# A change to a kernel

A Trainium2 kernel in raw Bass. Each change is traced through the code before it is run; then its result is given, and at the end why.

## The inputs

From the reference program:

~~~python
kernel_name = 'mk_prb_d4_jaxref_r8_2caa55'
~~~

The reference program's inputs, by name, type and shape:

~~~text
L0_attn_x: float32 [1, 2048, 128]
L0_attn_ln_g: float32 [128]
L0_attn_ln_b: float32 [128]
L0_attn_W_in: float32 [128, 512]
L0_attn_conv_w: float32 [256, 4]
L0_attn_conv_b: float32 [256]
L0_attn_W_x: float32 [256, 40]
L0_attn_W_dt: float32 [8, 256]
L0_attn_b_dt: float32 [256]
L0_attn_A_log: float32 [256, 16]
L0_attn_Dskip: float32 [256]
L0_attn_W_out: float32 [256, 128]
L0_ffn_w_gate: float32 [352, 128]
L0_ffn_w_up: float32 [352, 128]
L0_ffn_w_down: float32 [128, 352]
L1_attn_Wq: float32 [128, 128]
L1_attn_bq: float32 [128]
L1_attn_Wk: float32 [128, 128]
L1_attn_bk: float32 [128]
L1_attn_Wv: float32 [128, 128]
L1_attn_bv: float32 [128]
L1_attn_Wa: float32 [128, 1]
L1_attn_ba: float32 [1]
L1_attn_Wb: float32 [128, 1]
L1_attn_bb: float32 [1]
L1_attn_Wg: float32 [128, 128]
L1_attn_bg: float32 [128]
L1_attn_Wo: float32 [128, 128]
L1_attn_bo: float32 [128]
L1_ffn_router_w: float32 [8, 128]
L1_ffn_W1: float32 [8, 128, 512]
L1_ffn_b1: float32 [8, 512]
L1_ffn_W2: float32 [8, 512, 128]
L1_ffn_b2: float32 [8, 128]
L2_attn_Wq: float32 [128, 128]
L2_attn_bq: float32 [128]
L2_attn_Wk: float32 [128, 128]
L2_attn_bk: float32 [128]
L2_attn_Wv: float32 [128, 128]
L2_attn_bv: float32 [128]
L2_ffn_w_gate: int32 [384, 128]
L2_ffn_w_up: int32 [384, 128]
L2_ffn_w_down: int32 [128, 384]
L3_attn_Wq: float32 [128, 128]
L3_attn_bq: float32 [128]
L3_attn_Wk: float32 [128, 128]
L3_attn_bk: float32 [128]
L3_attn_Wv: float32 [128, 128]
L3_attn_bv: float32 [128]
L3_attn_Wo: float32 [128, 128]
L3_attn_bo: float32 [128]
L3_attn_m: float32 [16]
L3_ffn_w_gate: int32 [384, 128]
L3_ffn_w_up: int32 [384, 128]
L3_ffn_w_down: int32 [128, 384]
~~~

## The kernel

This version passes the check below. Parts that the changes do not touch are left out, as marked.

~~~python
import numpy as np
import concourse.bass as bass
from concourse import mybir
# ... lines 4 to 9 stand in the diff
ACT = mybir.ActivationFunctionType
AX = mybir.AxisListType
P = 128
T = 2048
TILES = T // P
BLK = 512
NBLK = T // BLK
TPB = BLK // P
LN_EPS = 1e-5
class Phase:
# ... lines 20 to 27 left out
    def sb(self, name, shape, dt=F32):
        return self.stack.enter_context(self.nc.sbuf_tensor(f"{self.name}_{name}", shape, dt))
    def sem(self, name):
        handle = self.nc.alloc_semaphore(f"{self.name}_{name}")
        Phase.semaphores.append(handle)
        return handle
# ... lines 34 to 39 left out
def blk(b):
    return bass.ts(b, BLK)
# ... lines 42 to 47 stand in the diff
        self.raw = ph.sb("raw", [P, len(layers), 3, HT, P], I32)
        self.wf = ph.sb("wf", [P, len(layers), 3, HT, P])
        self.loaded, self.cast, self.turned, self.copied = (ph.sem(n) for n in ("w_loaded", "w_cast", "w_turned", "w_copied"))
    def sync(self, sp):
        for n, layer in enumerate(self.layers):
            for i, w in enumerate(("w_gate", "w_up")):
                sp.dma_start(self.raw[:, n, i, :, :], self.W[f"L{layer}_ffn_{w}"].rearrange("(f p) d -> p f d", p=P)).then_inc(self.loaded, 16)
            sp.dma_start(self.raw[:, n, 2, :, :], self.W[f"L{layer}_ffn_w_down"].rearrange("p (f d) -> p f d", f=HT)).then_inc(self.loaded, 16)
    def scalar_cast(self, act):
        act.wait_ge(self.loaded, 48 * len(self.layers))
        self.nc.scalar.activation(self.wf[:, :, :, :, :], self.raw[:, :, :, :, :], ACT.Copy).then_inc(self.cast, 1)
    def tensor(self, pe, n):
        pe.wait_ge(self.cast, 1)
        if n >= len(self.banks):
            pe.wait_ge(self.copied, n - len(self.banks) + 1)
        for f in range(HT):
            last = self.nc.tensor.transpose(self.banks[n % len(self.banks)][:, bass.ts(f, P)], self.wf[:, n // 3, n % 3, f, :], self.S.ident[:, :])
        last.then_inc(self.turned, 1)
    def scalar(self, act, n):
# ... lines 67 to 73 stand in the diff
FT0 = 3
Q16 = 16
# ... lines 76 to 79 left out
def fp4_scale(nc, dve, src, tmp, steps, ready, n):
    amax, scale, inv, a, c = tmp
    wide = lambda v: v.unsqueeze(2).broadcast_to(list(src.shape))
    for i, make in enumerate((
            lambda: nc.vector.tensor_reduce(amax, src, AX.X, ALU.max, apply_absolute_value=True),
            lambda: nc.vector.tensor_scalar(scale, amax, 1.0 / 6.0, 1e-12, ALU.mult, ALU.max),
            lambda: nc.vector.reciprocal(inv, scale),
# ... lines 87 to 91 left out
def fp4_round(nc, pool, tmp, steps, ready, n):
    amax, scale, inv, a, c = tmp
    nc.gpsimd.tensor_tensor(a, a, c, ALU.add).then_inc(steps, 1)
    pool.wait_ge(steps, 2 * n + 1)
    nc.gpsimd.tensor_tensor(a, a, c, ALU.subtract).then_inc(steps, 1)
    pool.wait_ge(steps, 2 * n + 2)
    nc.gpsimd.tensor_tensor(a, a, scale.unsqueeze(2).broadcast_to(list(a.shape)), ALU.mult).then_inc(ready, 1)
def layer0_phases(nc, S, W):
    with Phase(nc, "l0") as big:
# ... lines 101 to 118 left out
        wdT = big.sb("wdT", [P, FT0, P])
# ... lines 120 to 126 left out
        zeroed, ln_loaded, cw_loaded, win_loaded, proj_loaded, ffn_loaded, rest_loaded = (
            big.sem(n) for n in ("zeroed", "ln_loaded", "cw_loaded", "win_loaded", "proj_loaded", "ffn_loaded", "rest_loaded"))
# ... lines 129 to 131 left out
        KIND = "DPDPTTPTTTPTTPTT" + (NBLK - 2) * "PTTPTTPTDTPTTPTT" + "PTTPTTPTDTPTTTTT"
# ... lines 133 to 136 left out
        with Phase(nc, "l0s") as ph:
            W2 = JT * BLK
# ... lines 139 to 142 left out
            b_all = ph.sb("b_all", [P, HRING * BLK + 16])
            c_wide = [v[:, 2 + at:2 + at + 2 * BLK].rearrange("p (s t) -> p s t", s=2)
                      for v in (c_rest, S.XF) for at in (0, 2 * BLK)]
            b_wide = [b_all[:, 2 + i * BLK:2 + (i + 1) * BLK] for i in range(HRING)]
# ... lines 147 to 156 left out
            xc = [ring[:, (RING + 2) * W2 + i * BLK:(RING + 2) * W2 + (i + 1) * BLK].rearrange("p (n q) -> p n q", q=Q16) for i in range(2)]
# ... lines 158 to 165 left out
            (stats_ready, moments_ready, sd_ready, norm_steps, v2_ready, sd2_ready, gains_ready, normed, normed2, turned, xm_ready,
             cw_wide, wins_ready) = (
                ph.sem(n) for n in ("stats_ready", "moments_ready", "sd_ready", "norm_steps", "v2_ready", "sd2_ready", "gains_ready", "normed",
                                    "normed2", "turned", "xm_ready", "cw_wide", "wins_ready"))
            (x_steps, x_scaled, x_round, xq_ready, w_steps, w_scaled, w_round, wq_ready, w_turned, w_copied) = (
                ph.sem(n) for n in ("x_steps", "x_scaled", "x_round", "xq_ready", "w_steps", "w_scaled", "w_round", "wq_ready", "w_turned", "w_copied"))
            (u_done, u_ready, z_done, z_ready, dbc_done, dbc_ready, dt_done, abs_ready, max_ready, ex_ready, q_ready, ln_ready, series, softened,
             dt_ready, dtu_ready, expd, negA_ready, diagD_ready) = (
                ph.sem(n) for n in ("u_done", "u_ready", "z_done", "z_ready", "dbc_done", "dbc_ready", "dt_done", "abs_ready", "max_ready",
                                    "ex_ready", "q_ready", "ln_ready", "series", "softened", "dt_ready", "dtu_ready", "expd", "negA_ready", "diagD_ready"))
            bc_stored = [ph.sem(f"bc_stored{b}") for b in range(NBLK)]
            decay = lambda n, j: S.bank[2 * (n % 2) + j]
            bank_b, bank_t, bank_y = S.bank[4], S.bank[5], S.bank[6:8]
            b_spread, bu_dve, bu_pool, decay_ready, h_ready, carried, hc_ready, y_added, gated = (
                ph.sem(n) for n in ("b_spread", "bu_dve", "bu_pool", "decay_ready", "h_ready", "carried", "hc_ready", "y_added", "gated"))
            last_ready, b_turned, b_kept, dtu_turned, dtu_kept, dtu_late, weighted, bu_turned = (
                ph.sem(n) for n in ("last_ready", "b_turned", "b_kept", "dtu_turned", "dtu_kept", "dtu_late", "weighted", "bu_turned"))
            b_loaded = [ph.sem(f"b_loaded{i}") for i in range(HRING)]
            c_loaded = [ph.sem(f"c_loaded{i}") for i in range(HRING)]
            block_of = lambda n: blk(n // DS)
            wide = lambda c: c.unsqueeze(1).broadcast_to([P, JT, BLK])
            with ph.block() as block:
                @block.sync
                def _(sp):
# ... lines 190 to 192 left out
                    def fetch(p):
# ... lines 194 to 198 left out
                        sp.dma_start(c_wide[at], bc_rows[s:s + 2, block_of(2 * p)].unsqueeze(0).broadcast_to([P, 2, BLK])).then_inc(c_loaded[at], 16)
                        for n in (2 * p, 2 * p + 1):
                            if KIND[n] == "P":
# ... lines 202 to 204 left out
                                sp.dma_start(b_wide[i % HRING], bc_rows[n % DS:n % DS + 1, block_of(n)].broadcast_to([P, BLK])).then_inc(b_loaded[i % HRING], 16)
# ... lines 206 to 383 left out
                def _(act):
# ... lines 385 to 396 left out
                    def mixer_in(b):
# ... lines 398 to 400 left out
                        nc.scalar.activation(XM[:, DC - 1 + b * BLK:DC - 1 + (b + 1) * BLK], S.bank[5][:, :], ACT.Identity,
                                             bias=b_col, scale=g_col).then_inc(xm_ready, 1)
                    def silu_u(b, j):
# ... lines 404 to 406 left out
                        nc.scalar.activation(UC[:, j, blk(b)], S.bank[j][:, :], ACT.Silu, bias=conv_b[j]).then_inc(u_ready, 1)
# ... lines 408 to 437 left out
                    def forget(n, j):
# ... lines 439 to 446 left out
                        dst = kept[number(n) % 2][:, j, :] if KIND[n] == "T" else decay(n, j)[:, :]
# ... lines 448 to 458 left out
                    def weight(n):
# ... lines 460 to 464 left out
                        for k in range(TPB):
                            last = nc.scalar.activation(buT[i % 2][:, k, :], dtuT[:, k, :], ACT.Identity,
                                                        scale=bT[:, n // DS * TPB + k, DR + n % DS:DR + n % DS + 1])
# ... lines 468 to 757 left out
        with Phase(nc, "l0f") as ph:
            UT = 2
            NU, UW, SETS = TILES // UT, UT * P, 3
            NQ = FF0 // Q16
            amax, scale, inv = ([ph.sb(f"{n}{i}", [P, UT, NQ]) for i in range(SETS)] for n in ("am", "sc", "in"))
            ha, hc_ = ([ph.sb(f"{n}{i}", [P, UT, NQ, Q16]) for i in range(SETS)] for n in ("ha", "hc"))
            xqT = DT[:, 0, :]
            sg = [ph.sb(f"sg{i}", [P, FF0]) for i in range(2 * UT)]
# ... lines 766 to 780 left out
            up_bank = lambda t: S.bank[2 + t % 4]
# ... lines 782 to 786 left out
            with ph.block() as block:
# ... lines 788 to 839 left out
                def _(pe):
# ... lines 841 to 857 left out
                    def turn(u):
# ... lines 859 to 862 left out
                        for f in range(FT0):
# ... lines 864 to 866 left out
                            dst = bank_co if f == 2 else bank_ab
# ... lines 868 to 939 left out
KVC = 2 * P + 2 + 8
NE, FFE = 8, 512
FE = FFE // P
# ... lines 943 to 952 left out
MIX_AT, TURN_AT, UNIT_AT = (5, 9, 13), (11, 15), (12, 14)
# ... lines 954 to 971 left out
def layer1_phases(nc, S, W):
    with Phase(nc, "l1") as big:
        KVA = big.sb("KVA", [P, CH, KVC])
        E = Experts(nc, S, big)
        col = lambda w: w.rearrange("(p a) -> p a", a=1)
        row = lambda w: w.rearrange("(a p) -> a p", a=1)
        with Phase(nc, "l1at") as att:
# ... lines 979 to 994 left out
            with Phase(nc, "l1m") as ph:
# ... lines 996 to 1002 left out
                hid = [piece(FE * BLK).rearrange("p (f c) -> p f c", f=FE) for i in range(2)]
# ... lines 1004 to 1019 left out
                wt, bwide = (prep[:, at:at + KVC] for at in (10 * BLK, 10 * BLK + KVC))
# ... lines 1021 to 1033 left out
                before = ph.sb("before", [P, P])
# ... lines 1035 to 1042 left out
                xcols = lambda b: S.XF[:, S.XPAD + b * BLK:S.XPAD + (b + 1) * BLK]
# ... lines 1044 to 1064 left out
                with ph.block() as block:
# ... lines 1066 to 1317 left out
                    def _(act):
# ... lines 1319 to 1329 left out
                        def decay(q):
# ... lines 1331 to 1333 left out
                            nc.scalar.activation(KT[q % 2], S.bank[0][:, :], ACT.Copy).then_inc(kt_ready, 1)
                            nc.scalar.activation(KBT[q % 2], S.bank[1][:, :], ACT.Copy).then_inc(kt_ready, 1)
# ... lines 1336 to 1342 left out
                            nc.scalar.activation(DEC[:, quads(q), :], DEC[:, quads(q), :], ACT.Exp, scale=-1.0).then_inc(dec_exp, 1)
# ... lines 1344 to 1347 left out
                        def copy_x(b):
                            act.wait_ge(x_turned, b + 1)
                            nc.scalar.activation(xcols(b), S.bank[4 + b % 2][:, :], ACT.Copy).then_inc(xf_ready, 1)
# ... lines 1351 to 1363 left out
                        for b in range(NBLK):
                            act.wait_ge(gate_done, b + 1)
# ... lines 1366 to 1371 left out
                        nc.scalar.activation(S.fade[:, :], S.msig[:, :], ACT.Exp, scale=-float(np.log(T))).then_inc(fade_ready, 1)
                        nc.scalar.activation(ab2[:, :, :], KVA[:, :, 2 * P:2 * P + 2], ACT.Abs).then_inc(ab_ready, 1)
                        act.wait_ge(ab_ready, 1)
                        nc.scalar.activation(ey2[:, :, :], ab2[:, :, :], ACT.Exp, scale=-1.0).then_inc(ey_ready, 1)
# ... lines 1376 to 1380 left out
                        nc.scalar.activation(probT[0:CH, :], bank_pt[0:CH, 0:P], ACT.Copy).then_inc(probT_ready, 1)
# ... lines 1382 to 1390 left out
                        for b in range(NBLK):
                            act.wait_ge(pr_done, b + 1)
                            nc.scalar.activation(prow[:, blk(b)], S.bank[b][:, :], ACT.Copy).then_inc(prow_ready, 1)
# ... lines 1394 to 1396 left out
                        nc.scalar.activation(rn[:, :], lss[:, :], ACT.Exp, scale=-0.5).then_inc(rn_ready, 1)
# ... lines 1398 to 1407 left out
                        nc.scalar.activation(gT[0:CH, :], bank_gt[0:CH, 0:P], ACT.Copy).then_inc(gT_ready, 1)
                        nc.scalar.activation(kdf[:, :], dif[:, :], ACT.Exp).then_inc(e_ready, 1)
                        scale_rows(1)
                        for j in range(CH):
# ... lines 1412 to 1417 left out
                            if 8 <= j < 12:
                                for t in range((j - 8) * TPB, (j - 7) * TPB):
                                    nc.scalar.activation(V[:, t, :], V[:, t, :], ACT.Copy, scale=beta[:, t:t + 1]).then_inc(v_ready, 1)
                        act.wait_ge(ranked, CH)
                        act.wait_ge(bg_ready, 1)
                        for t in range(CH):
                            last = nc.scalar.activation(KBG[:, t, :], K[:, t, :], ACT.Copy, scale=bg[:, t:t + 1])
                        last.then_inc(kbg_ready, 1)
                        for l in range(LEVELS):
                            for q in range(NBLK):
                                act.wait_ge(y_done, l * NBLK + q + 1)
                                nc.scalar.activation(flat(Y[:, q, :, :]), S.bank[2 * q][:, :], ACT.Copy).then_inc(y_ready, 1)
                        for q in range(NBLK):
                            act.wait_ge(w_done, q + 1)
                            nc.scalar.activation(flat(NWT[:, quads(q), :]), S.bank[2 * q + 1][:, :], ACT.Copy, scale=-1.0).then_inc(w_ready, 1)
                    @block.vector
                    def _(dve):
# ... lines 1435 to 1486 left out
                        for h in range(2):
# ... lines 1488 to 1500 left out
                            if h == 0:
# ... lines 1502 to 1504 left out
                                nc.vector.tensor_copy(bwide, S.bank[6][:, 0:KVC]).then_inc(bwide_ready, 1)
# ... lines 1506 to 1514 left out
                        for t in range(CH):
                            dve.wait_ge(kv_done, t + 1)
                            nc.vector.tensor_tensor(KVA[:, t, :], S.bank[t % 4][:, 0:KVC], bwide, ALU.add).then_inc(biased, 1)
                        dve.wait_ge(biased, CH)
                        step(nc.vector.tensor_reduce(mx[:, :], LG, AX.X, ALU.max))
                        nc.vector.tensor_tensor(sh, LG, eight(mx[:, :]), ALU.subtract).then_inc(sh_ready, 1)
# ... lines 1521 to 1540 left out
                        nc.vector.tensor_tensor(la2[:, :, :], mn2[:, :, :], ln2[:, :, :], ALU.subtract).then_inc(la_ready, 1)
# ... lines 1542 to 1544 left out
                        nc.vector.tensor_tensor(dif[:, :], bank_g[:, CH:2 * CH], g[:, :], ALU.subtract).then_inc(dif_ready, 1)
# ... lines 1546 to 1548 left out
                        for j in range(CH):
                            compare(j)
                            if j in (0, 11, 15):
                                zero.vector_out(dve, (0, 11, 15).index(j))
# ... lines 1553 to 1570 left out
                        for l in range(LEVELS):
                            for q in range(NBLK):
                                dve.wait_ge(z_done, l * NBLK + q + 1)
                                if l < LEVELS - 1:
                                    nc.vector.tensor_tensor(flat(TD[:, quads(q), :]), flat(TD[:, quads(q), :]), S.bank[2 * q + 1][:, :], ALU.subtract).then_inc(t_new, 1)
                                nc.vector.tensor_tensor(flat(TT[:, quads(q), :]), flat(TT[:, quads(q), :]), S.bank[2 * q][:, :],
                                                        ALU.subtract).then_inc(t_new, 1 if l < LEVELS - 1 else 2)
            clear_semaphores(nc, lasting)
            with Phase(nc, "l1s") as ph:
# ... lines 1580 to 1583 left out
                UT = [ph.sb(f"UT{i}", [P, P]) for i in range(2)]
# ... lines 1585 to 1598 left out
                hid = [work[:, i * HT * BLK:(i + 1) * HT * BLK].rearrange("p (f c) -> p f c", f=HT) for i in range(2)]
                wall = E.wall[:, :, :, :].rearrange("p e i f -> p (e i f)")
                at = 0
                def piece(n):
# ... lines 1603 to 1611 stand in the diff
                qk = [qk0, flat(KD[:, :, :])[:, 0:2 * BLK].rearrange("p (k d) -> p k d", k=TPB)]
                kvT, m2, heads, ss, nrm, rn3 = (KD[:, 8 + i, :] for i in range(6))
                qhT = QT
                qT = [piece(GW * QW) for i in range(2)]
                kT = [piece(GW * QW + 2 * REACH) for i in range(2)]
                v = [piece(GW * P).rearrange("p (j d) -> p j d", d=P) for i in range(2)]
# ... lines 1618 to 1623 stand in the diff
                (x_turned, xg_act, xg_dve, h_done, h_act, h_dve, y_done, ys_ready) = (
                    ph.sem(n) for n in ("x_turned", "xg_act", "xg_dve", "h_done", "h_act", "h_dve", "y_done", "ys_ready"))
                identb_made, qg_ready = (ph.sem(n) for n in ("identb_made", "qg_ready"))
                gathered = [ph.sem(f"gathered{b}") for b in range(NBLK)]
# ... lines 1628 to 1633 stand in the diff
                                        "ex_ready", "tot_ready", "rtot_ready", "pr_ready", "pr_turned", "pT_ready", "lo_done", "lo_ready"))
                gate_done, up_done, silu_done, hid_done, down_done, stored = (
                    ph.sem(n) for n in ("gate_done", "up_done", "silu_done", "hid_done", "down_done", "stored"))
                (late_loaded, heads_made, qkv_done, biased, squared, summed, rooted, clipped, rn_ready, unit, bo_added, q_turned, qhT_ready, kv_done,
                 kvT_ready, m2_done, m2_ready, o3_done, finished, written) = (
                    ph.sem(n) for n in ("late_loaded", "heads_made", "qkv_done", "biased", "squared", "summed", "rooted", "clipped", "rn_ready", "unit",
                                        "bo_added", "q_turned", "qhT_ready", "kv_done", "kvT_ready", "m2_done", "m2_ready", "o3_done", "finished", "written"))
                GX = -(-SLOTS // BLK)
                wide = lambda q: min(BLK, SLOTS - q * BLK)
# ... lines 1643 to 1646 left out
                NF = 2 * NBLK * HT
                gate_bank = [S.bank[i] for i in (6, 6, 2, 0, 2)] + [S.bank[0] for n in range(5, NF)]
                up_bank = [S.bank[i] for i in (7, 7, 3, 1, 7)] + [S.bank[1 + (n + 1) % 2] for n in range(5, NF)]
                out_bank, bank_t, bank_kv = S.bank[3], S.bank[4:6], S.bank[6]
                weights = lambda b: S.ffn[2 + b // NBLK]
                rows = lambda b: slice(b % NBLK * TPB, (b % NBLK + 1) * TPB)
                tokens = lambda b: range(b % NBLK * TPB, (b % NBLK + 1) * TPB)
                xcols = lambda b: S.XF[:, S.XPAD + b % NBLK * BLK:S.XPAD + (b % NBLK + 1) * BLK]
                with ph.block() as block:
                    @block.sync
                    def _(sp):
# ... lines 1658 to 1667 left out
                        for i, n in enumerate("qkv"):
                            sp.dma_start(wqkv3[:, i, :], W["L3_attn_W" + n]).then_inc(late_loaded, 16)
                            sp.dma_start(bwide[:, bass.ts(i, P)], row(W["L3_attn_b" + n]).broadcast_to([P, P])).then_inc(late_loaded, 16)
                        sp.dma_start(wo3[:, :], W["L3_attn_Wo"]).then_inc(late_loaded, 16)
                        sp.dma_start(bow[:, :], row(W["L3_attn_bo"]).broadcast_to([P, P])).then_inc(late_loaded, 16)
# ... lines 1673 to 1677 left out
                    def _(pool):
                        def fetch(b):
                            for t in range(b * TPB, (b + 1) * TPB):
                                nc.gpsimd.indirect_dma_start(out=S.XNT[:, t, :], out_offset=None, in_=S.gy,
                                                             in_offset=bass.IndirectOffsetOnAxis(ap=S.slot[:, t:t + 1], axis=0)).then_inc(gathered[b], 16)
# ... lines 1683 to 1688 stand in the diff
                            pool.wait_ge(root_steps, b + 1)
                            nc.gpsimd.tensor_tensor(rstd[:, rows(b)], var[:, rows(b)], power[:, :], ALU.pow).then_inc(rstd_ready, 1)
# ... lines 1691 to 1704 left out
                        root(1)
# ... lines 1706 to 1713 stand in the diff
                        def scale(b):
# ... lines 1715 to 1725 left out
                        for n, (base, cm, st) in enumerate(((0, 1, -HD), (HD - 1, -1, HD))):
                            pool.wait_ge(heads_made, n + 1)
# ... lines 1728 to 1742 stand in the diff
                    def _(pe):
# ... lines 1744 to 1814 left out
                        def mixed(b):
# ... lines 1816 to 1821 left out
                            elif b == 2:
                                pe.wait_ge(hid_done, 1)
                            else:
                                pe.wait_ge(silu_done, 2)
# ... lines 1826 to 1828 left out
                        def turn(b):
# ... lines 1830 to 1832 left out
                            elif b == 1:
                                pe.wait_ge(hid_done, 2)
                            else:
                                pe.wait_ge(xf_ready, b)
                            if b == NBLK:
                                pe.wait_ge(hid_done, HT + 2)
# ... lines 1839 to 1841 left out
                        def project(g):
                            q0, nw = GROUPS[g][0], len(GROUPS[g])
                            nq, k0 = nw * QW, S.XPAD + GROUPS[g][0] - REACH
                            pe.wait_ge(xf_ready, min(g + 1, NBLK))
                            if g == 0:
# ... lines 1847 to 1849 left out
                                pe.wait_ge(silu_done, HT)
# ... lines 1851 to 1861 left out
                        def scores(g):
                            nw = len(GROUPS[g])
                            bank = bank_s[g % 2]
                            if g == 0:
                                pe.wait_ge(identb_made, 1)
                                pe.wait_ge(hid_done, HT)
# ... lines 1868 to 1900 left out
                                last = nc.tensor.matmul(bank_o[:, bass.ts(j, QW)], v[g % 2][:, j, :], pT[:, bass.ts(j, QW)], start=True, stop=True)
                            last.then_inc(lo_done, 1)
# ... lines 1903 to 1909 stand in the diff
                                pe.wait_ge(silu_done, 1)
                            elif n == 2:
# ... lines 1912 to 1915 left out
                                pe.wait_ge(v_ready, NG)
                            elif n == 5:
# ... lines 1918 to 1924 stand in the diff
                                pe.wait_ge(ss_new, CH - 1)
                            elif n == 3:
                                pe.wait_ge(k_ready, NG)
                            elif n == 4:
# ... lines 1929 to 1935 stand in the diff
                                pe.wait_ge(lowered, NG)
                            else:
# ... lines 1938 to 1942 left out
                            for f in range(HT):
                                pe.wait_ge(hid_done, b * HT + f + 1)
                                for k in range(TPB):
                                    last = nc.tensor.matmul(out_bank[:, bass.ts(k, P)], hid[b % 2][:, f, bass.ts(k, P)], wdT[:, f, :],
                                                            start=(b >= NBLK and f == 0 and k == 0), stop=(f == HT - 1 and k == TPB - 1 and not mixed_rows))
# ... lines 1948 to 1951 left out
                        def heads_project(b):
                            pe.wait_ge(xf_ready, NBLK + b + 1)
# ... lines 1954 to 1959 left out
                            for k in range(TPB):
# ... lines 1961 to 1964 left out
                                nc.tensor.matmul(bank_t[k % 2][:, 0:3 * P], S.XF[:, c:c + P], flat(wqkv3[:, :, :]), start=True, stop=True).then_inc(qkv_done, 1)
# ... lines 1966 to 1985 left out
                        def units(b):
                            for f in range(HT):
                                gate_up(b * HT + f)
# ... lines 1989 to 1999 left out
                        for c in range(BEFORE, CH):
# ... lines 2001 to 2007 left out
                            if c in MIX_AT:
                                mixed(MIX_AT.index(c))
                            if c in TURN_AT:
                                turn(TURN_AT.index(c))
                            if c in UNIT_AT:
                                gate_up(UNIT_AT.index(c))
# ... lines 2014 to 2022 left out
                        for g in range(NG):
# ... lines 2024 to 2026 left out
                            else:
                                gate_up(HT + g + 2 - NG)
# ... lines 2029 to 2033 left out
                        gate_up(HT + 2)
# ... lines 2035 to 2047 left out
                        nc.tensor.matmul(bank_x[:, 0:P], kvT, wo3[:, :], start=True, stop=True).then_inc(m2_done, 1)
# ... lines 2049 to 2055 left out
                    def _(act):
                        def carry(c):
                            r = c % 2
                            act.wait_ge(u_done, c + 1)
                            nc.scalar.activation(U[r][:, :], S.bank[0][:, 0:P], ACT.Copy).then_inc(u_ready, 1)
# ... lines 2061 to 2063 left out
                            nc.scalar.activation(UT[r][:, :], S.bank[1][:, 0:P], ACT.Copy).then_inc(ut_ready, 1)
                        def experts():
                            for q in range(0, GX, 2):
                                act.wait_ge(x_turned, q + 1)
                                nc.scalar.activation(XG[:, q * BLK:q * BLK + wide(q)], S.bank[q][:, 0:wide(q)], ACT.Copy).then_inc(xg_act, 1)
# ... lines 2069 to 2073 left out
                                    nc.scalar.activation(hidx[e % 2][:, f, :], S.bank[f][:, 0:CAP], ACT.Relu,
                                                         bias=E.b1[:, e * FE + f:e * FE + f + 1]).then_inc(h_act, 1)
# ... lines 2076 to 2086 stand in the diff
                            act.wait_ge(q_done, g + 1)
                            if g >= 2:
# ... lines 2089 to 2092 left out
                        def values(g):
# ... lines 2094 to 2097 left out
                            nc.scalar.activation(v[g % 2][:, 0:nw, :], bank_v[:, 0:nw * P].rearrange("p (j d) -> p j d", d=P), ACT.Copy).then_inc(v_ready, 1)
                        def exponents(g):
                            nw = len(GROUPS[g])
                            act.wait_ge(lowered, g + 1)
                            nc.scalar.activation(ex[g % 2][:, 0:nw, :], ex[g % 2][:, 0:nw, :], ACT.Exp, scale=SCALE).then_inc(ex_ready, 1)
                        def copy_rows(g):
# ... lines 2104 to 2107 left out
                            nc.scalar.activation(pT[:, 0:nq], bank_p[:, 0:nq], ACT.Copy).then_inc(pT_ready, 1)
# ... lines 2109 to 2118 left out
                        for c in range(BEFORE, CH):
# ... lines 2120 to 2125 stand in the diff
                        act.wait_ge(loaded, 16 * 7)
                        queries_keys(0)
                        values(0)
                        exponents(0)
# ... lines 2130 to 2135 stand in the diff
                                exponents(g + 1)
# ... lines 2137 to 2143 left out
                        def heads_queries(b):
                            act.wait_ge(q_turned, b + 1)
                            nc.scalar.activation(qhT[:, blk(b)], bank_t[0][:, :], ACT.Copy).then_inc(qhT_ready, 1)
# ... lines 2147 to 2153 left out
                            nc.scalar.activation(nrm, ss, ACT.Sqrt).then_inc(rooted, 1)
                        def silus(b):
# ... lines 2156 to 2164 stand in the diff
                            if b:
                                heads_queries(b - 1)
# ... lines 2167 to 2169 left out
                        nc.scalar.activation(m2, bank_x[:, 0:P], ACT.Copy).then_inc(m2_ready, 1)
                    @block.vector
                    def _(dve):
# ... lines 2173 to 2188 left out
                        def experts():
                            for q in range(1, GX, 2):
                                dve.wait_ge(x_turned, q + 1)
                                nc.vector.tensor_copy(XG[:, q * BLK:q * BLK + wide(q)], S.bank[q][:, 0:wide(q)]).then_inc(xg_dve, 1)
# ... lines 2193 to 2225 left out
                        def normalise(b):
                            dve.wait_ge(rstd_ready, b + 1)
                            for t in tokens(b):
                                last = nc.vector.tensor_scalar(S.XNT[:, t, :], S.X[:, t, :], mv[:, t, 0:1], rstd[:, t:t + 1], ALU.subtract, ALU.mult)
                            last.then_inc(normed, 1)
                        def hidden(n):
                            b, f = divmod(n, HT)
                            dve.wait_ge(up_done, n + 1)
# ... lines 2234 to 2240 stand in the diff
                            s = bank_s[g % 2][0:QW, 0:nw * P].rearrange("p (j d) -> p j d", d=P)
                            nc.vector.tensor_reduce(mx[:, g % 2, 0:nw], s, AX.X, ALU.max).then_inc(mx_ready, 1)
# ... lines 2243 to 2245 left out
                            nc.vector.tensor_tensor(ex[g % 2][:, 0:nw, :], s, mx[:, g % 2, 0:nw].unsqueeze(2).broadcast_to([QW, nw, P]),
                                                    ALU.subtract).then_inc(lowered, 1)
# ... lines 2248 to 2264 left out
                        def heads_bias(b, ks):
                            if b >= 2:
                                dve.wait_ge(kv_done, b - 1)
                            for k in ks:
                                dve.wait_ge(qkv_done, b * TPB + k + 1)
                                nc.vector.tensor_tensor(qkv[b % 2][:, k, :], bank_t[k % 2][:, 0:3 * P], bwide[:, :], ALU.add).then_inc(biased, 1)
# ... lines 2271 to 2291 left out
                        for c in range(BEFORE, CH):
# ... lines 2293 to 2298 left out
                            if c in HID_AT:
                                hidden(HID_AT.index(c))
                            if c in SUM_AT:
                                moments(SUM_AT.index(c))
                            if c in NORM_AT:
                                normalise(NORM_AT.index(c))
# ... lines 2305 to 2317 left out
                        for n in range(HT, 2 * HT):
# ... lines 2319 to 2321 left out
                        hidden(2 * HT)
                        hidden(2 * HT + 1)
                        normalise(NBLK)
                        hidden(2 * HT + 2)
                        for b in range(NBLK):
                            n = (b + 3) * HT
# ... lines 2328 to 2345 left out
                        for n in range((2 * NBLK - 1) * HT, 2 * NBLK * HT):
# ... lines 2347 to 2354 left out
class Experts:
    def __init__(self, nc, S, big):
        self.w0 = big.sb("w0", [P, 2, FFE])
# ... lines 2358 to 2363 left out
        self.zero_loaded, self.rows_loaded, self.masked, self.added, self.b2_ready = (
            big.sem(n) for n in ("zero_loaded", "rows_loaded", "masked", "added", "b2_ready"))
        self.w_loaded = [big.sem(f"w_loaded{e}") for e in range(NE)]
        self.scattered = big.sem("scattered")
        self.stored = big.sem("stored")
        self.stores = 2 * 16 * (NE - 1)
    def both(self, e):
        return self.wall[:, e - 1, :, :] if e else self.w0[:, :, :]
# ... lines 2372 to 2395 left out
class ExpertZero:
    def __init__(self, nc, S, E, ph, hid, up_bank, out_bank):
        self.nc, self.S, self.E, self.hid, self.up_bank, self.out_bank = nc, S, E, hid, up_bank, out_bank
        self.h_done, self.h_ready, self.y_done, self.y_ready = (ph.sem(n) for n in ("zh_done", "zh_ready", "zy_done", "zy_ready"))
    def tensor_up(self, pe, j):
        b, f = divmod(j, FE)
        at = self.S.XPAD + b * BLK
        if j >= 2:
            pe.wait_ge(self.h_ready, j - 1)
        self.nc.tensor.matmul(self.up_bank[j % 2][:, :], self.E.up(0)[:, bass.ts(f, P)], self.S.XF[:, at:at + BLK],
                              start=True, stop=True).then_inc(self.h_done, 1)
    def tensor_out(self, pe, t):
# ... lines 2408 to 2412 left out
        for f in range(FE):
            last = self.nc.tensor.matmul(out, self.hid[b % 2][:, f, bass.ts(k, P)], self.E.down(0)[:, f, :], start=(f == 0), stop=(f == FE - 1))
        last.then_inc(self.y_done, 1)
    def scalar_up(self, act, j):
# ... lines 2417 to 2420 left out
        self.nc.scalar.activation(self.hid[b % 2][:, f, :], self.up_bank[j % 2][:, :], ACT.Relu, bias=self.E.b1[:, f:f + 1]).then_inc(self.h_ready, 1)
# ... lines 2422 to 2430 left out
def program(nc, W, out):
    S = Shared()
    Phase.semaphores = []
    with Phase(nc, "all") as ph:
        S.bank = [ph.stack.enter_context(nc.psum_tensor(f"bank{i}", [P, 512], F32)) for i in range(8)]
        S.XPAD = 2
        S.chained = CHAINED
        S.X = ph.sb("X", [P, TILES, P])
        S.XNT = ph.sb("XNT", [P, TILES, P])
        S.TMPT = ph.sb("TMPT", [P, TILES, P])
        S.XF = ph.sb("XF", [P, T + 2 * S.XPAD])
        S.OUTF = ph.sb("OUTF", [P, T])
        S.ident = ph.sb("ident", [P, P])
# ... lines 2444 to 2450 stand in the diff
        S.out = out.rearrange("a (n p) d -> p (a n) d", p=P)
        S.gy = nc.dram_tensor("gy", (SLOTS + T, P), F32, kind="Internal").ap()
        S.x_loaded = [ph.sem(f"x_loaded{b}") for b in range(NBLK)]
        const = ph.sem("const")
# ... lines 2455 to 2488 left out
~~~

## The check

Each version is built for the chip and then run in the instruction-level simulator with its race detector on. The run must end, and the outputs must be finite and agree with the reference within bounds. A version can fail by a data race, a semaphore race, a deadlock, NaN or inf, wrong values, a read of memory that it has not written, or a refusal by the build. The simulator fills memory that was never written with NaN and refuses most reads of bytes that still belong to an earlier tile.

## Change 1, to the kernel above

~~~diff
--- before.py
+++ after.py
@@ -4,6 +4,7 @@
 from contextlib import ExitStack
 F32 = mybir.dt.float32
 BF16 = mybir.dt.bfloat16
+F32R = mybir.dt.float32r
 I32 = mybir.dt.int32
 U32 = mybir.dt.uint32
 ALU = mybir.AluOpType
@@ -42,6 +43,7 @@
 HID = 384
 HT = HID // P
 FFN_LAYERS = (2, 3)
+QSCALE = 1.0 / 127.0
 class FfnWeights:
     def __init__(self, nc, S, W, layers, ph, banks):
         self.nc, self.S, self.W, self.layers, self.banks = nc, S, W, layers, banks
@@ -67,7 +69,7 @@
         act.wait_ge(self.turned, n + 1)
         wguT, wdT = self.S.ffn[self.layers[n // 3]]
         dst = wguT[:, n % 3, :] if n % 3 < 2 else wdT[:, :, :].rearrange("p f d -> p (f d)")
-        self.nc.scalar.activation(dst, self.banks[n % len(self.banks)][:, 0:HID], ACT.Copy, scale=1.0 / 127.0).then_inc(self.copied, 1)
+        self.nc.scalar.activation(dst, self.banks[n % len(self.banks)][:, 0:HID], ACT.Copy, scale=1.0 if n % 3 < 2 else QSCALE).then_inc(self.copied, 1)
 DI, DS, DC, DR = 256, 16, 4, 8
 JT = DI // P
 FF0 = 352
@@ -1603,9 +1605,9 @@
                     nonlocal at
                     at += n
                     return wall[:, at - n:at]
-                wqkv3 = ph.sb("wqkv3", [P, 3, P])
-                bwide = ph.sb("bwide", [P, 3 * P])
-                wo3, bow = (ph.sb(n, [P, P]) for n in ("wo3", "bow"))
+                w0 = E.w0[:, :, :].rearrange("p i f -> p (i f)")
+                wqkv3, bwide = w0[:, 0:3 * P].rearrange("p (i d) -> p i d", d=P), w0[:, 3 * P:6 * P]
+                wo3, bow = w0[:, 6 * P:7 * P], w0[:, 7 * P:8 * P]
                 flat = lambda a: a.rearrange("p k d -> p (k d)")
                 qkv = [flat(a[:, :, :])[:, 0:TPB * 3 * P].rearrange("p (k d) -> p k d", k=TPB) for a in (TT, NWT)]
                 sq, qk0 = (flat(DEC[:, :, :])[:, i * 2 * BLK:(i + 1) * 2 * BLK].rearrange("p (k d) -> p k d", k=TPB) for i in range(2))
@@ -1618,6 +1620,7 @@
                 ex, pr = ([piece(GW * P)[0:QW, :].rearrange("p (j d) -> p j d", d=P) for i in range(2)] for n in range(2))
                 pT = piece(GW * QW)
                 sg = [piece(BLK) for i in range(2)]
+                xhi, xlo = ([ph.sb(f"{n}{i}", [P, BLK], F32R) for i in range(2)] for n in ("xhi", "xlo"))
                 (loaded, zeroed, u_done, ut_done, u_ready, ut_ready, s_done, st_new, ss_new, p_done, p_ready, o_done, og_ready, yo_done) = (
                     ph.sem(n) for n in ("loaded", "zeroed", "u_done", "ut_done", "u_ready", "ut_ready", "s_done", "st_new", "ss_new", "p_done",
                                         "p_ready", "o_done", "og_ready", "yo_done"))
@@ -1628,6 +1631,7 @@
                 (row_added, x_ready, stats_ready, moments_ready, power_made, root_steps, rstd_ready, normed, row_turned, xf_ready) = (
                     ph.sem(n) for n in ("row_added", "x_ready", "stats_ready", "moments_ready", "power_made", "root_steps", "rstd_ready",
                                         "normed", "row_turned", "xf_ready"))
+                xhi_ready, xlo_ready = (ph.sem(n) for n in ("xhi_ready", "xlo_ready"))
                 (q_done, k_done, v_done, q_ready, k_ready, v_ready, scored, mx_ready, lowered, ex_ready, tot_ready, rtot_ready, pr_ready,
                  pr_turned, pT_ready, lo_done, lo_ready) = (
                     ph.sem(n) for n in ("q_done", "k_done", "v_done", "q_ready", "k_ready", "v_ready", "scored", "mx_ready", "lowered",
@@ -1683,6 +1687,11 @@
                         def add_rows(b):
                             pool.wait_ge(gathered[b], 16 * TPB)
                             nc.gpsimd.tensor_tensor(S.X[:, rows(b), :], S.X[:, rows(b), :], S.XNT[:, rows(b), :], ALU.add).then_inc(row_added, 1)
+                        def lower_part(b):
+                            pool.wait_ge(xhi_ready, b + 1)
+                            if b >= 2:
+                                pool.wait_ge(up_done, (b - 1) * HT)
+                            nc.gpsimd.tensor_tensor(xlo[b % 2][:, :], xcols(b), xhi[b % 2][:, :].bitcast(F32), ALU.subtract).then_inc(xlo_ready, 1)
                         def root(b):
                             pool.wait_ge(moments_ready, b + 1)
                             nc.gpsimd.tensor_scalar(var[:, rows(b)], mv[:, rows(b), 1], LN_EPS, None, ALU.add).then_inc(root_steps, 1)
@@ -1706,8 +1715,12 @@
                         fetch(3)
                         add_rows(2)
                         add_rows(3)
+                        lower_part(0)
                         root(2)
+                        lower_part(1)
                         root(3)
+                        lower_part(2)
+                        lower_part(3)
                         def add_bias(b):
                             pool.wait_ge(normed, NBLK + b + 1)
                             nc.gpsimd.tensor_tensor(S.X[:, rows(b), :], S.X[:, rows(b), :], bow[:, :].unsqueeze(1).broadcast_to([P, TPB, P]), ALU.add).then_inc(bo_added, 1)
@@ -1728,15 +1741,19 @@
                             nc.gpsimd.affine_select(out=heads.rearrange("p (h e) -> p h e", e=HD), in_=heads.rearrange("p (h e) -> p h e", e=HD),
                                                     compare_op=ALU.is_ge, fill=0.0, base=base,
                                                     pattern=[[st, HEADS], [0, HD]], channel_multiplier=cm).then_inc(heads_made, 1)
+                        lower_part(NBLK)
                         root(NBLK + 1)
                         add_bias(0)
                         scale(0)
+                        lower_part(NBLK + 1)
                         root(NBLK + 2)
                         add_bias(1)
                         scale(1)
+                        lower_part(NBLK + 2)
                         root(NBLK + 3)
                         add_bias(2)
                         scale(2)
+                        lower_part(NBLK + 3)
                         add_bias(3)
                         scale(3)
                     @block.tensor
@@ -1903,7 +1920,8 @@
                         def gate_up(n):
                             b, f = divmod(n, HT)
                             wguT = weights(b)[0]
-                            pe.wait_ge(xf_ready, b + 1)
+                            pe.wait_ge(xhi_ready, b + 1)
+                            pe.wait_ge(xlo_ready, b + 1)
                             if n == 0:
                                 pe.wait_ge(x_ready, 2)
                             elif n == 1:
@@ -1918,7 +1936,8 @@
                                 pe.wait_ge(silu_done, 4)
                             else:
                                 pe.wait_ge(silu_done, n)
-                            nc.tensor.matmul(gate_bank[n][:, :], wguT[:, 0, bass.ts(f, P)], xcols(b), start=True, stop=True).then_inc(gate_done, 1)
+                            nc.tensor.matmul(gate_bank[n][:, :], wguT[:, 0, bass.ts(f, P)], xhi[b % 2][:, :], start=True, stop=False)
+                            nc.tensor.matmul(gate_bank[n][:, :], wguT[:, 0, bass.ts(f, P)], xlo[b % 2][:, :], start=False, stop=True).then_inc(gate_done, 1)
                             if n == 1:
                                 pe.wait_ge(x_ready, 3)
                             elif n == 2:
@@ -1929,7 +1948,8 @@
                                 pe.wait_ge(xf_ready, NBLK)
                             elif n >= 5:
                                 pe.wait_ge(hid_done, n - 1)
-                            nc.tensor.matmul(up_bank[n][:, :], wguT[:, 1, bass.ts(f, P)], xcols(b), start=True, stop=True).then_inc(up_done, 1)
+                            nc.tensor.matmul(up_bank[n][:, :], wguT[:, 1, bass.ts(f, P)], xhi[b % 2][:, :], start=True, stop=False)
+                            nc.tensor.matmul(up_bank[n][:, :], wguT[:, 1, bass.ts(f, P)], xlo[b % 2][:, :], start=False, stop=True).then_inc(up_done, 1)
                         def down(b, mixed_rows=False):
                             wdT = weights(b)[1]
                             if b == 0:
@@ -2076,11 +2096,16 @@
                         def copy_x(b):
                             act.wait_ge(row_turned, b + 1)
                             nc.scalar.activation(xcols(b), bank_x[:, :], ACT.Copy).then_inc(xf_ready, 1)
+                        def upper_part(b):
+                            act.wait_ge(xf_ready, b + 1)
+                            if b >= 2:
+                                act.wait_ge(up_done, (b - 1) * HT)
+                            nc.scalar.activation(xhi[b % 2][:, :], xcols(b), ACT.Copy).then_inc(xhi_ready, 1)
                         def silu(n):
                             act.wait_ge(gate_done, n + 1)
                             if n >= 2:
                                 act.wait_ge(hid_done, n - 1)
-                            nc.scalar.activation(sg[n % 2], gate_bank[n][:, :], ACT.Silu).then_inc(silu_done, 1)
+                            nc.scalar.activation(sg[n % 2], gate_bank[n][:, :], ACT.Silu, scale=QSCALE).then_inc(silu_done, 1)
                         def queries_keys(g):
                             nq = len(GROUPS[g]) * QW
                             nk = nq + 2 * REACH
@@ -2120,6 +2145,7 @@
                             carry(c)
                             if c in TURN_AT:
                                 copy_x(TURN_AT.index(c))
+                                upper_part(TURN_AT.index(c))
                             if c in UNIT_AT:
                                 silu(UNIT_AT.index(c))
                         silu(2)
@@ -2130,6 +2156,7 @@
                         queries_keys(1)
                         values(1)
                         copy_x(2)
+                        upper_part(2)
                         for g in range(NG):
                             copy_rows(g)
                             if g + 1 < NG:
@@ -2156,9 +2183,11 @@
                             for f in range(HT):
                                 silu(b * HT + f)
                         silus(1)
+                        upper_part(3)
                         silus(2)
                         for b in range(NBLK):
                             copy_x(NBLK + b)
+                            upper_part(NBLK + b)
                             heads_squares(b)
                             silus(b + 3)
                             heads_root(b)
@@ -2234,7 +2263,7 @@
                             dve.wait_ge(silu_done, n + 1)
                             if f == 0 and b >= 2:
                                 dve.wait_ge(down_done, b - 1)
-                            nc.vector.tensor_tensor(hid[b % 2][:, f, :], up_bank[n][:, :], sg[n % 2], ALU.mult).then_inc(hid_done, 1)
+                            nc.vector.scalar_tensor_tensor(hid[b % 2][:, f, :], up_bank[n][:, :], QSCALE, sg[n % 2], ALU.mult, ALU.mult).then_inc(hid_done, 1)
                         def largest(g):
                             nw = len(GROUPS[g])
                             dve.wait_ge(scored, g + 1)
@@ -2444,7 +2473,7 @@
         S.ones = ph.sb("ones", [P, P])
         S.eps = ph.sb("eps", [P, 1])
         S.one_col = S.ones
-        S.ffn = {layer: (ph.sb(f"wguT{layer}", [P, 2, HID]), ph.sb(f"wdT{layer}", [P, HT, P])) for layer in FFN_LAYERS}
+        S.ffn = {layer: (ph.sb(f"wguT{layer}", [P, 2, HID], F32R), ph.sb(f"wdT{layer}", [P, HT, P])) for layer in FFN_LAYERS}
         S.slot = ph.sb("slot", [P, TILES], U32)
         S.mask = ph.sb("mask", [P, 3, P], BF16)
         S.mwide, S.msig, S.fade = (ph.sb(n, [P, 1]) for n in ("mwide", "msig", "fade"))
~~~

### Trace

1. The hunks in order.
 - `F32R` and `QSCALE` are added.
 - `FfnWeights.scalar` copies gate/up weights with scale 1.0 and down weights with `QSCALE`.
 - `wqkv3`, `bwide`, `wo3` and `bow` become views of `E.w0`.
 - New buffers are `xhi` and `xlo`, two each of [P, 512] F32R. New semaphores are `xhi_ready` and `xlo_ready`.
 - GpSimd gains `lower_part(b)` for b = 0..7, and ScalarE gains `upper_part(b)`.
 - `gate_up` replaces its `xf_ready` wait with two new waits and splits each matmul in two.
 - `silu` and `hidden` apply `QSCALE`.
 - `wguT` becomes F32R.

2. Is the arithmetic the same? Gate and up results are now 127 times larger. `ACT.Silu, scale=QSCALE` restores the gate before the function, as `func(scale * in + bias)`. `scalar_tensor_tensor(..., QSCALE, sg, mult, mult)` restores up once. Down keeps `QSCALE` in its copy. The weights come from an I32 buffer. At a 1/127 scale they are presumably small integers, which a reduced-mantissa format holds exactly. `xlo = x - xhi` keeps the residual, so the sum of the two products carries close to full precision. All three factors are accounted for.

3. Accumulation. The gate pair is `start=True, stop=False` then `start=False, stop=True`, in one bank, on one queue with nothing between. Matmuls complete in program order. The first clears the bank's bits and writes 512 columns, and the second adds. For n=0 the banks are 6 and 7, and for n≥5 they are 0 and 1 or 2, so up never shares gate's bank. The increments sit on the second matmul, so `gate_done` and `up_done` keep their counts.

4. Operand legality. Both matmul operands are F32R. `wguT`, `xhi` and `xlo` are written as F32R by ScalarE and GpSimd. `lower_part` touches only SBUF, which GpSimd needs. `hidden` has one PSUM input, `up_bank`, and `sg` is in SBUF. Whether the builder limits F32R writers is not something the Trainium skill says. No printed line suggests a refusal.

5. Views of `w0`. `E.w0` is [P, 2, 512], 1024 columns. The views take 0..384, 384..768, 768..896 and 896..1024, an exact fit. Is expert 0 still read in `l1s`? `ExpertZero` reads `E.up(0)` and `E.down(0)` in `l1m`, whose block ends before `l1s`. `self.stores = 2 * 16 * (NE - 1)` fits an `l1s` that serves experts 1..7. The expert loop's range is left out. The `late_loaded` DMAs refill all four views before their readers, under the same semaphore as before.

6. Space. 1024 floats are removed and 2048 added, so the net is +4 KiB per partition in `l1s`. The total cannot be formed from the printed lines.

7. Reuse of `xhi` and `xlo`. `upper_part(2)` overwrites `xhi[0]` after `up_done >= 3`, when n=0,1,2 have completed. For b=3 the value is 6 and for b=7 it is 18 (n=15..17, block 5). GpSimd's read of `xhi[0]` in `lower_part(0)` precedes `xlo_ready` 1, which those matmuls waited for. `lower_part` has the same guard for `xlo`. The counts are exact.

8. Can `copy_x(4)` overwrite `xcols(0)` while GpSimd reads it? ScalarE passes `silus(2)` first, meaning `gate_done` 9, which implies `xlo_ready` 3. `copy_x(5)` follows `silus(3)` (`xlo_ready` 4), and the later ones are covered likewise. ScalarE's read of its own fresh `xcols` is guarded by `act.wait_ge(xf_ready, b + 1)`. The removed PE wait on `xf_ready` is implied by `xhi_ready`.

9. Deadlock at the start. `gate_up(0)`, issued at c=12, needs `xlo_ready` 1. GpSimd reaches `lower_part(0)` after `root(1)`, `fetch(3)`, `add_rows(2)` and `add_rows(3)`. `root(1)` needs `moments_ready` 2, which follows `mixed(1)` at c=9. `SUM_AT` is left out; it would have to lie at c=12 or later to close this cycle, and `turn(1)` at 15 leaves little room for that. `xhi_ready` 1 comes at c=11. `mixed(2)` needs `hid_done` 1 and `mixed(3)` needs `silu_done` 2. Both need only `xlo_ready` 1, which comes before `root(2)`. `lower_part(1)` needs `xhi_ready` 2 from c=15, and `turn(1)` needs `hid_done` 2, which block 0 supplies.

10. Deadlock in the middle. `upper_part(2)` waits for `up_done` 3. ScalarE has already passed `silu(2)` and `queries_keys(0)`, so PE has gone beyond `gate_up(2)`. `upper_part(3)` follows `silus(1)` (`gate_done` 6) and waits for `up_done` 6, and up n=5 needs `hid_done` 4. VectorE can reach that since `silu_done` is already 6. The fourth `copy_x` is left out, but the wait `xf_ready, NBLK` at up n=4 needs it before block 1 finishes. `lower_part(3)` holds GpSimd until then. The later `root(4)` feeds `normalise(NBLK)`, which VectorE runs only after `hidden(7)`, and block 2 needs just `xlo_ready` 3.

11. Deadlock in the last loop. `lower_part(4)` precedes `root(5)` and waits for `xhi_ready` 5 and `up_done` 9. `upper_part(4)` follows `silus(2)` and `copy_x(4)`; up n=8 waits for `hid_done` 7, which comes before `normalise(4)`. Neither needs `root(5)`. `lower_part(5)` sits behind `scale(0)`: does `gate_up(15)` then wait for something behind itself? ScalarE runs `heads_queries(0)`, which needs `q_turned` 1 and so scaled heads, before `silus(5)`. PE's gate matmuls for n≥5 otherwise need `silu_done >= n`. PE must therefore turn the queries before completing unit 5 anyway, and if it turns them before `gate_up(15)` no cycle forms. That placement is in lines left out, though whole `units` calls make it the only workable one. The same holds for `lower_part(6)` behind `scale(1)` and `lower_part(7)` behind `scale(2)`. `copy_x(5)` needs `root(5)`, issued before `lower_part(5)`.

12. Semaphores. Each new one has a single incrementing engine and monotone waits, so only one order of increments can meet a wait. Both come from `ph.sem`, which records them in the list for clearing.

13. Weighing. No fault follows from the printed lines. The remaining risks are the extra 4 KiB, an unseen ordering around GpSimd's longer queue (step 9), and F32R rules of the builder. The riskiest new access is GpSimd's read of `xcols(b)` against `copy_x(b + 4)`. It is closed by `pe.wait_ge(xlo_ready, b + 1)` together with ScalarE's `act.wait_ge(gate_done, n + 1)`. The forecast is that the version passes.

Verdict before the run: it passes the check (chance of passing: 77 in 100).

### Result

The version passed the check. It also gave the right result on a Trainium2 chip.

## Why change 1 passed

A near version deadlocked:

~~~text
DeadlockException: Deadlock detected!
simulate(): machine quiescent with 24 timeline(s) still parked — deadlock:
  Core 0: ACT waits for PE, PE waits for ACT.
  Core 0: ACT is stuck at I-7032 (Activation, kernel.py:2102): l1s_up_done (Sem173) is 3 and must be >= 6. PE I-6412 (Matmult, kernel.py:1952) would add 1, but comes 41 instructions after I-6355, where PE is stuck; 20 more instructions would add to it.
  Core 0: PE is stuck at I-6355 (Matmult, kernel.py:1877): l1s_v_ready (Sem160) is 2 and must be >= 3. ACT I-7035 (Activation, kernel.py:2122) would add 1, but comes 2 instructions after I-7032, where ACT is stuck; 2 more instructions would add to it.
[cut]
~~~

From that version to this one:

~~~diff
--- before.py
+++ after.py
@@ -2097,4 +2097,5 @@
                             act.wait_ge(row_turned, b + 1)
                             nc.scalar.activation(xcols(b), bank_x[:, :], ACT.Copy).then_inc(xf_ready, 1)
+                        def upper_part(b):
                             act.wait_ge(xf_ready, b + 1)
                             if b >= 2:
@@ -2145,4 +2146,5 @@
                             if c in TURN_AT:
                                 copy_x(TURN_AT.index(c))
+                                upper_part(TURN_AT.index(c))
                             if c in UNIT_AT:
                                 silu(UNIT_AT.index(c))
@@ -2155,4 +2157,5 @@
                         values(1)
                         copy_x(2)
+                        upper_part(2)
                         for g in range(NG):
                             copy_rows(g)
@@ -2181,7 +2184,9 @@
                                 silu(b * HT + f)
                         silus(1)
+                        upper_part(3)
                         silus(2)
                         for b in range(NBLK):
                             copy_x(NBLK + b)
+                            upper_part(NBLK + b)
                             heads_squares(b)
                             silus(b + 3)
~~~

The fragile place is the reuse of `xhi[1]` by block 3. `upper_part(3)` waits for `up_done` >= (3 - 1) * 3 = 6, which the second up matmul of `gate_up(5)` supplies. PE issues `gate_up(5)` only after its `for g in range(NG)` loop.

In the near version this wait was part of `copy_x`. The message shows ACT at I-7032 with `up_done` 3 where 6 is needed. PE stands at I-6355 with `v_ready` 2 where 3 is needed. The third `v_ready` increment, in `values`, comes 2 instructions after I-7032, while a needed up matmul is 41 instructions after I-6355. The call of `copy_x(3)` is not printed, but 6 fits only b = 3.

This version leaves `copy_x(3)` in place and issues `upper_part(3)` after `silus(1)`. `silu(5)` has then waited for `gate_done` 6 and `hid_done` 4, so up n=5, with its `pe.wait_ge(hid_done, n - 1)` = 4, finds that wait already met. No matmul before `gate_up(9)` reads block 3's `xhi`; only GpSimd's `lower_part(3)` reads it sooner.

The deciding rule comes from code and message: an engine's queue must not wait for an increment that lies behind work needing a later instruction of that same queue.

The trace in hindsight. The forecast was right. Step 10 decided it: it ties `upper_part(3)` to `silus(1)`, `gate_done` 6 and `hid_done` 4. It does not say that an earlier position would block `values`.

Step 11 is false in "gate matmuls for n≥5 otherwise need `silu_done >= n`": the `elif n == 5` branch waits for `silu_done` 4, and the general rule starts at n = 6.

Step 9 guessed at `SUM_AT`. Step 10 leaned on the unprinted call of `copy_x(3)`, and step 11 on the unprinted turn of the queries. The run settles those orders, as well as space and the build's acceptance of F32R. The chip result shows that the values hold there too.

To carry over. When a copy is split off into a reused two-slot buffer, trace the new slot-free wait at each call site, and check that the engine it waits for needs nothing issued later on the waiting engine's own queue.
